# First hand-synchronised Bass version of the fused pre-norm block: causal attention followed by the token-shift channel mix, with split float32r matmuls

A Trainium2 kernel in raw Bass, reviewed for correctness before it was run.

## The reference

~~~python
import numpy as np
import jax
import jax.numpy as jnp
def _softmax(x, axis=-1):
    return jax.nn.softmax(x, axis=axis)
def _gelu(x):
    return jax.nn.gelu(x, approximate=True)
def _silu(x):
    return jax.nn.silu(x)
def _sigmoid(x):
    return jax.nn.sigmoid(x)
def _layernorm(x, axis=-1, eps=1e-05):
    m = jnp.mean(x, axis=axis, keepdims=True)
    v = jnp.var(x, axis=axis, keepdims=True)
    return (x - m) / jnp.sqrt(v + eps)
def _scatter_add(tgt, idx, src, axis=0):
    return tgt.at[idx].add(src)
def _segment_sum(src, seg, n):
    return jax.ops.segment_sum(src, seg, n)
kernel_name = 'mk_seq_preln_d1_jaxref_r4_57722a'
def setup_inputs(seed: int=0):
    np.random.seed(seed)
    _w = jnp.asarray
    def _L0_attn_setup():
        import jax, jax.numpy as jnp
        import numpy as np
        HIDDEN, KEY_DIM, VALUE_DIM = (256, 256, 256)
        BATCH, SEQ = (8, 512)
        key = jax.random.key(seed)
        ks = jax.random.split(key, 9)
        s = lambda fan_in: 1.0 / np.sqrt(fan_in)
        return {'y_all': jax.random.normal(ks[0], (BATCH, SEQ, HIDDEN), dtype=jnp.float32), 'Wq': jax.random.uniform(ks[1], (HIDDEN, KEY_DIM), jnp.float32, -s(HIDDEN), s(HIDDEN)), 'bq': jax.random.uniform(ks[2], (KEY_DIM,), jnp.float32, -s(HIDDEN), s(HIDDEN)), 'Wk': jax.random.uniform(ks[3], (HIDDEN, KEY_DIM), jnp.float32, -s(HIDDEN), s(HIDDEN)), 'bk': jax.random.uniform(ks[4], (KEY_DIM,), jnp.float32, -s(HIDDEN), s(HIDDEN)), 'Wv': jax.random.uniform(ks[5], (HIDDEN, VALUE_DIM), jnp.float32, -s(HIDDEN), s(HIDDEN)), 'bv': jax.random.uniform(ks[6], (VALUE_DIM,), jnp.float32, -s(HIDDEN), s(HIDDEN)), 'Wo': jax.random.uniform(ks[7], (VALUE_DIM, HIDDEN), jnp.float32, -s(VALUE_DIM), s(VALUE_DIM)), 'bo': jax.random.uniform(ks[8], (HIDDEN,), jnp.float32, -s(VALUE_DIM), s(VALUE_DIM))}
    _L0_attn_in = _L0_attn_setup()
    def _L0_ffn_setup():
        import jax, jax.numpy as jnp
        import numpy as np
        DIM = 256
        def _reference_tuple_inner(x, W_r, W_k, W_v, mu_r, mu_k):
            B, T, C = x.shape
            x_prev = jnp.concatenate([jnp.zeros((B, 1, C), x.dtype), x[:, :-1, :]], axis=1)
            xr = mu_r * x + (1.0 - mu_r) * x_prev
            xk = mu_k * x + (1.0 - mu_k) * x_prev
            r = jax.nn.sigmoid(jnp.einsum('btc,dc->btd', xr, W_r))
            k = jnp.einsum('btc,dc->btd', xk, W_k)
            k_act = jnp.square(jax.nn.relu(k))
            out = r * jnp.einsum('btc,dc->btd', k_act, W_v)
            new_state = x[:, -1, :]
            return (out, new_state)
        key = jax.random.key(seed)
        ks = jax.random.split(key, 6)
        B, T, C = (8, 512, DIM)
        x = jax.random.normal(ks[0], (B, T, C), dtype=jnp.float32)
        s = 1.0 / np.sqrt(C)
        W_r = jax.random.uniform(ks[1], (C, C), jnp.float32, -s, s)
        W_k = jax.random.uniform(ks[2], (C, C), jnp.float32, -s, s)
        W_v = jax.random.uniform(ks[3], (C, C), jnp.float32, -s, s)
        mu_r = jax.random.uniform(ks[4], (C,), jnp.float32)
        mu_k = jax.random.uniform(ks[5], (C,), jnp.float32)
        return {'x': x, 'W_r': W_r, 'W_k': W_k, 'W_v': W_v, 'mu_r': mu_r, 'mu_k': mu_k}
    _L0_ffn_in = _L0_ffn_setup()
    _d = {'L0_attn_y_all': _L0_attn_in['y_all'], 'L0_attn_Wq': _L0_attn_in['Wq'], 'L0_attn_bq': _L0_attn_in['bq'], 'L0_attn_Wk': _L0_attn_in['Wk'], 'L0_attn_bk': _L0_attn_in['bk'], 'L0_attn_Wv': _L0_attn_in['Wv'], 'L0_attn_bv': _L0_attn_in['bv'], 'L0_attn_Wo': _L0_attn_in['Wo'], 'L0_attn_bo': _L0_attn_in['bo'], 'L0_ffn_W_r': _L0_ffn_in['W_r'], 'L0_ffn_W_k': _L0_ffn_in['W_k'], 'L0_ffn_W_v': _L0_ffn_in['W_v'], 'L0_ffn_mu_r': _L0_ffn_in['mu_r'], 'L0_ffn_mu_k': _L0_ffn_in['mu_k']}
    _x0 = _d['L0_attn_y_all']
    _d['L0_attn_y_all'] = jax.random.normal(jax.random.fold_in(jax.random.key(seed), 1), (2, 2048, 256), dtype=_x0.dtype)
    del _x0
    return _d
def reference(L0_attn_y_all, L0_attn_Wq, L0_attn_bq, L0_attn_Wk, L0_attn_bk, L0_attn_Wv, L0_attn_bv, L0_attn_Wo, L0_attn_bo, L0_ffn_W_r, L0_ffn_W_k, L0_ffn_W_v, L0_ffn_mu_r, L0_ffn_mu_k):
    def _L0_attn_ref(y_all, Wq, bq, Wk, bk, Wv, bv, Wo, bo):
        import jax, jax.numpy as jnp
        import numpy as np
        HIDDEN, KEY_DIM, VALUE_DIM = (256, 256, 256)
        BATCH, SEQ = (8, 512)
        B, T, H = y_all.shape
        dk = Wq.shape[1]
        q = (y_all @ Wq + bq) / jnp.sqrt(jnp.asarray(dk, y_all.dtype))
        k = y_all @ Wk + bk
        v = y_all @ Wv + bv
        scores = jnp.einsum('bid,bjd->bij', q, k)
        causal = jnp.tril(jnp.ones((T, T), dtype=bool))
        scores = jnp.where(causal, scores, -jnp.inf)
        weights = jax.nn.softmax(scores, axis=-1)
        ctx = jnp.einsum('bij,bjd->bid', weights, v)
        return ctx @ Wo + bo
    def _L0_ffn_ref(x, W_r, W_k, W_v, mu_r, mu_k):
        import jax, jax.numpy as jnp
        import numpy as np
        DIM = 256
        def _reference_tuple_inner(x, W_r, W_k, W_v, mu_r, mu_k):
            B, T, C = x.shape
            x_prev = jnp.concatenate([jnp.zeros((B, 1, C), x.dtype), x[:, :-1, :]], axis=1)
            xr = mu_r * x + (1.0 - mu_r) * x_prev
            xk = mu_k * x + (1.0 - mu_k) * x_prev
            r = jax.nn.sigmoid(jnp.einsum('btc,dc->btd', xr, W_r))
            k = jnp.einsum('btc,dc->btd', xk, W_k)
            k_act = jnp.square(jax.nn.relu(k))
            out = r * jnp.einsum('btc,dc->btd', k_act, W_v)
            new_state = x[:, -1, :]
            return (out, new_state)
        return _reference_tuple_inner(x, W_r, W_k, W_v, mu_r, mu_k)[0]
    x = L0_attn_y_all
    x = x + _L0_attn_ref(_layernorm(x, axis=-1), L0_attn_Wq, L0_attn_bq, L0_attn_Wk, L0_attn_bk, L0_attn_Wv, L0_attn_bv, L0_attn_Wo, L0_attn_bo)
    x = x + _L0_ffn_ref(_layernorm(x, axis=-1), L0_ffn_W_r, L0_ffn_W_k, L0_ffn_W_v, L0_ffn_mu_r, L0_ffn_mu_k)
    return x
_drawn_inputs = setup_inputs
def setup_inputs(seed=0):
    import zlib
    import numpy as np
    out = dict(_drawn_inputs(seed))
    spreads = {}
    factors = {'L0_attn_Wq': 6.078,
     'L0_attn_bq': 8.0,
     'L0_attn_Wk': 6.06,
     'L0_attn_bk': 64.0,
     'L0_ffn_W_r': 3.164,
     'L0_ffn_mu_r': 6.373,
     'L0_attn_bv': 2.752}
    for name, (base, spread) in spreads.items():
        noise = np.random.default_rng([zlib.crc32(name.encode()), seed]).standard_normal(out[name].shape)
        drawn = base * np.exp(spread * noise) if base else spread * noise
        out[name] = jnp.asarray(drawn.astype(out[name].dtype))
    for name, factor in factors.items():
        out[name] = (out[name] * factor).astype(out[name].dtype)
    return out
~~~

## The kernel

A first version; none has passed the check yet.

The kernel runs LayerNorm, causal attention, LayerNorm and channel mix for two sequences of 2048 tokens, in eight groups of 512 tokens spread over all five engines with explicit semaphores. It folds Wk·Wqᵀ and Wv·Wo once, so that each group needs only a key-side and a value-side projection. The key-only bias term becomes an extra column of the value product. Attention is an online softmax over 512-key chunks, with scores, transposes and value products in a three-stage pipeline. Large products use high and low float32r halves in three passes to keep close to fp32 accuracy.

~~~python
import concourse.bass as bass
from concourse import mybir
from contextlib import ExitStack
def attention_channel_mix_block(nc, y, wq, bq, wk, bk, wv, bv, wo, bo, w_r, w_k, w_v, mu_r, mu_k, out):
    f32, f32r = mybir.dt.float32, mybir.dt.float32r
    ALU, ACT = mybir.AluOpType, mybir.ActivationFunctionType
    B, T, C = y.shape
    P = 128
    KC = C // P
    TG = 4
    GW = TG * P
    GB = T // GW
    NG = B * GB
    SCALE = float(C) ** -0.5
    MASKED = -3.0e38
    EPS = 1e-5
    STEPS = [[(c, p) for c in range(g + 1) for p in range(TG)] for g in (G % GB for G in range(NG))]
    FIRST = [sum(len(s) for s in STEPS[:G]) for G in range(NG + 1)]
    def width(G, c, p):
        return (p + 1) * P if c == G % GB else GW
    y_t = y.rearrange("b (n p) c -> p (b n) c", p=P)
    out_t = out.rearrange("b (n p) c -> p (b n) c", p=P)
    ctx = ExitStack()
    with ctx:
        def sb(name, shape, dt=f32):
            return ctx.enter_context(nc.sbuf_tensor(name, shape, dt))
        def sem(name):
            return ctx.enter_context(nc.semaphore(name))
        x_in = sb("x_in", [P, 2, TG, C])
        xhat = sb("xhat", [P, TG, C])
        o_sum = sb("o_sum", [P, TG, C])
        x1 = sb("x1", [P, TG, C])
        h_out = sb("h_out", [P, TG, C])
        sig = sb("sig", [P, TG, C])
        xT_hi, xT_lo = sb("xT_hi", [P, KC, GW], f32r), sb("xT_lo", [P, KC, GW], f32r)
        kT_hi, kT_lo = sb("kT_hi", [P, KC, T], f32r), sb("kT_lo", [P, KC, T], f32r)
        v_hi, v_lo = sb("v_hi", [P, T // P, C], f32r), sb("v_lo", [P, T // P, C], f32r)
        e_row = sb("e_row", [P, T])
        DIAG = [P * (p * (p + 1) // 2) for p in range(TG + 1)]
        e_diag = sb("e_diag", [P, DIAG[TG]])
        e_col = sb("e_col", [P, TG])
        prob = sb("prob", [P, 2, GW])
        pT_hi, pT_lo = sb("pT_hi", [P, 2, GW], f32r), sb("pT_lo", [P, 2, GW], f32r)
        hT = sb("hT", [P, 2, KC, GW + 1])
        mix = sb("mix", [P, 2 * KC, GW])
        mix_hi, mix_lo = sb("mix_hi", [P, 2 * KC, GW], f32r), sb("mix_lo", [P, 2 * KC, GW], f32r)
        act = sb("act", [P, KC, GW])
        act_hi, act_lo = sb("act_hi", [P, KC, GW], f32r), sb("act_lo", [P, KC, GW], f32r)
        wkq_hi, wkq_lo = sb("wkq_hi", [P, KC, C], f32r), sb("wkq_lo", [P, KC, C], f32r)
        wvo_hi, wvo_lo = sb("wvo_hi", [P, KC, C + 2], f32r), sb("wvo_lo", [P, KC, C + 2], f32r)
        ffn_hi, ffn_lo = sb("ffn_hi", [P, 3, KC, C], f32r), sb("ffn_lo", [P, 3, KC, C], f32r)
        cols = sb("cols", [P, 8, KC])
        BQ, BK, BV, MU_R, MU_K, OM_R, OM_K = range(7)
        smalls = sb("smalls", [P, 8])
        bkq = sb("bkq", [P, KC])
        e_const = sb("e_const", [P, 1])
        b_out = sb("b_out", [P, C])
        ident = sb("ident", [P, P])
        minus_half = sb("minus_half", [P, TG])
        stats = sb("stats", [P, TG, 6])
        mean_var = sb("mean_var", [P, TG, 2])
        var_eps = sb("var_eps", [P, TG])
        rstd = sb("rstd", [P, TG])
        stats2 = sb("stats2", [P, TG, 6])
        mean_var2 = sb("mean_var2", [P, TG, 2])
        var_eps2 = sb("var_eps2", [P, TG])
        rstd2 = sb("rstd2", [P, TG])
        row_max = sb("row_max", [P, 2, TG])
        neg_max = sb("neg_max", [P, TG])
        alpha = sb("alpha", [P, TG])
        row_sum = sb("row_sum", [P, TG])
        part_sum = sb("part_sum", [P, TG])
        inv_sum = sb("inv_sum", [P, TG])
        raw_k, raw_q = h_out[:, 0:2, :], h_out[:, 2:4, :]
        raw_v, raw_o = x1[:, 0:2, :], x1[:, 2:4, :]
        raw_ffn = mix[:, 0:3, :].rearrange("p m (k c) -> p m k c", k=KC)
        wkT = act[:, 0, :].rearrange("p (k c) -> p k c", k=KC)
        wqT = act[:, 1, :].rearrange("p (k c) -> p k c", k=KC)
        wvT = prob[:, 1, :].rearrange("p (k c) -> p k c", k=KC)
        bo_rows = sig[:, 0, :]
        bank_s, bank_p, bank_o, bank_g = [
            [ctx.enter_context(nc.psum_tensor(f"{n}{i}", [P, GW], f32)) for i in range(2)] for n in ("S", "PT", "O", "G")]
        ffn_bank = (bank_g[1], bank_s[0], bank_s[1])
        x_loaded = [sem(f"x_loaded{i}") for i in range(2)]
        (w_loaded, col_loaded, ffn_loaded, stored, const_ready, fold_ready, fold_moved, fold_split,
         bias_ready, ffn_ready, ffn_high, ffn_split, om_ready, stat1, var1_ready, eps1_ready, rstd1_ready, xhat_ready, xb_ready,
         xT_ready, xT_high, xT_split, kT_ready, kT_high, kT_split, v_ready, v_high, v_split, ecol_ready,
         e_ready, e_copied, mask_ready, s_ready, s_used, nmax_ready, exp_done, alpha_done, pT_ready, pT_high,
         pT_split, sum_done, inv_ready, o_ready, o_added, x1_ready, stat2, var2_ready, eps2_ready, rstd2_ready,
         h_ready, hT_ready, hT_copied, prev_ready, mu_done, mixed, mix_high, mix_split, k_ready, k_relu,
         squared, act_high, act_split, r_ready, r_exp, sig_plus, sig_ready, ff_ready, ff_used, out_ready) = [sem(n) for n in (
            "w_loaded col_loaded ffn_loaded stored const_ready fold_ready fold_moved fold_split "
            "bias_ready ffn_ready ffn_high ffn_split om_ready stat1 var1_ready eps1_ready rstd1_ready xhat_ready xb_ready "
            "xT_ready xT_high xT_split kT_ready kT_high kT_split v_ready v_high v_split ecol_ready "
            "e_ready e_copied mask_ready s_ready s_used nmax_ready exp_done alpha_done pT_ready pT_high "
            "pT_split sum_done inv_ready o_ready o_added x1_ready stat2 var2_ready eps2_ready rstd2_ready "
            "h_ready hT_ready hT_copied prev_ready mu_done mixed mix_high mix_split k_ready k_relu "
            "squared act_high act_split r_ready r_exp sig_plus sig_ready ff_ready ff_used out_ready").split()]
        block = ctx.enter_context(nc.Block())
        def halves(w):
            return w.rearrange("(k p) c -> p k c", p=P)
        def store(sp, G):
            for i in range(2):
                sp.wait_ge(out_ready, 2 * G + i + 1)
                t = G * TG + 2 * i
                sp.dma_start(out_t[:, t:t + 2, :], h_out[:, 2 * i:2 * i + 2, :]).then_inc(stored, 16)
        @block.sync
        def _(sp):
            sp.dma_start(raw_k, halves(wk)).then_inc(w_loaded, 16)
            sp.dma_start(raw_q, halves(wq)).then_inc(w_loaded, 16)
            sp.dma_start(x_in[:, 0], y_t[:, 0:TG, :]).then_inc(x_loaded[0], 16)
            sp.dma_start(raw_v, halves(wv)).then_inc(w_loaded, 16)
            sp.dma_start(raw_o, halves(wo)).then_inc(w_loaded, 16)
            sp.dma_start(bo_rows, bo.rearrange("(a c) -> a c", a=1).to_broadcast([P, C])).then_inc(w_loaded, 16)
            for i, w in enumerate((w_k, w_r, w_v)):
                sp.dma_start(raw_ffn[:, i], halves(w)).then_inc(ffn_loaded, 16)
            for G in range(1, NG + 1):
                if G < NG:
                    if G >= 2:
                        sp.wait_ge(x1_ready, TG * (G - 1))
                    sp.dma_start(x_in[:, G % 2], y_t[:, G * TG:(G + 1) * TG, :]).then_inc(x_loaded[G % 2], 16)
                if G >= 2:
                    store(sp, G - 2)
            store(sp, NG - 1)
            sp.wait_ge(stored, 32 * NG)
        @block.gpsimd
        def _(pool):
            g = nc.gpsimd
            g.memset(ident[:], 0.0).then_inc(const_ready, 1)
            g.memset(minus_half[:], -0.5).then_inc(const_ready, 1)
            pool.wait_ge(const_ready, 2)
            g.affine_select(out=ident[:], in_=ident[:], compare_op=ALU.not_equal, fill=1.0, base=0,
                            pattern=[[-1, P]], channel_multiplier=1).then_inc(const_ready, 1)
            def rsqrt(mv, ve, rs, ready, eps_done, done, G):
                pool.wait_ge(ready, G + 1)
                g.tensor_scalar(ve[:], mv[:, :, 1], EPS, None, ALU.add).then_inc(eps_done, 1)
                pool.wait_ge(eps_done, G + 1)
                g.tensor_tensor(rs[:], ve[:], minus_half[:], ALU.pow).then_inc(done, 1)
            def add_bias(G):
                pool.wait_ge(xhat_ready, G + 1)
                pool.wait_ge(bias_ready, 1)
                for t in range(TG):
                    last = g.tensor_tensor(x_in[:, G % 2, t, :], x_in[:, G % 2, t, :], b_out[:], ALU.add)
                last.then_inc(xb_ready, 1)
            rsqrt(mean_var, var_eps, rstd, var1_ready, eps1_ready, rstd1_ready, 0)
            add_bias(0)
            def add_and_release(G):
                for i in range(2):
                    pool.wait_ge(ff_used, 2 * G + i + 1)
                    s = slice(2 * i, 2 * i + 2)
                    g.tensor_tensor(h_out[:, s, :], h_out[:, s, :], x1[:, s, :], ALU.add).then_inc(out_ready, 1)
            for G in range(NG):
                pool.wait_ge(e_copied, G + 1)
                e0 = (G % GB) * GW
                for p in range(TG):
                    w = (p + 1) * P
                    g.affine_select(out=e_diag[:, DIAG[p]:DIAG[p] + w], in_=e_row[:, e0:e0 + w],
                                    compare_op=ALU.is_ge, fill=MASKED, base=p * P,
                                    pattern=[[-1, w]], channel_multiplier=1).then_inc(mask_ready, 1)
                if G > 0:
                    add_and_release(G - 1)
                if G + 1 < NG:
                    rsqrt(mean_var, var_eps, rstd, var1_ready, eps1_ready, rstd1_ready, G + 1)
                    add_bias(G + 1)
                rsqrt(mean_var2, var_eps2, rstd2, var2_ready, eps2_ready, rstd2_ready, G)
                for j in range(2 * KC):
                    pool.wait_ge(mix_high, 2 * KC * G + j + 1)
                    g.tensor_tensor(mix_lo[:, j], mix[:, j], mix_hi[:, j].bitcast(f32), ALU.subtract)\
                        .then_inc(mix_split, 1)
                for h in range(KC):
                    pool.wait_ge(act_high, KC * G + h + 1)
                    g.tensor_tensor(act[:, h], act[:, h], act[:, h], ALU.mult).then_inc(squared, 1)
                    pool.wait_ge(squared, KC * G + h + 1)
                    g.tensor_tensor(act_lo[:, h], act[:, h], act_hi[:, h].bitcast(f32), ALU.subtract)\
                        .then_inc(act_split, 1)
            add_and_release(NG - 1)
        @block.scalar
        def _(sc):
            a = nc.scalar
            with nc.allow_non_contiguous_dma(reason="vectors of 256 numbers, once"):
                for i, vec in enumerate((bq, bk, bv, mu_r, mu_k)):
                    sc.dma_start(cols[:, i, :], vec.rearrange("(k p) -> p k", p=P)).then_inc(col_loaded, 16)
            for i, (dst, src) in enumerate(((wkT, bank_g[0]), (wqT, bank_g[1]), (wvT, bank_s[0]))):
                sc.wait_ge(fold_ready, i + 1)
                a.activation(dst, src[:].rearrange("p (k c) -> p k c", k=KC), ACT.Copy).then_inc(fold_moved, 1)
            def high(dst, src, done, **kw):
                a.activation(dst, src, ACT.Copy, **kw).then_inc(done, 1)
            def xT_part(G, h):
                sc.wait_ge(xT_ready, KC * G + h + 1)
                high(xT_hi[:, h], bank_g[h][:], xT_high)
            def kT_part(G, h):
                sc.wait_ge(kT_ready, KC * G + h + 1)
                if G == 0 and h == 0:
                    sc.wait_ge(fold_split, 3)
                g0 = (G % GB) * GW
                a.activation(kT_hi[:, h, g0:g0 + GW], bank_s[h][:], ACT.Identity, bias=bkq[:, h:h + 1]).then_inc(kT_high, 1)
            def v_part(G, t):
                sc.wait_ge(v_ready, TG * G + t + 1)
                high(v_hi[:, (G % GB) * TG + t, :], (bank_p + bank_o)[t][:, 0:C], v_high)
            def e_part(G):
                sc.wait_ge(e_ready, G + 1)
                g0 = (G % GB) * GW
                high(e_row[:, g0:g0 + GW], bank_g[0][:], e_copied)
            for h in range(KC):
                xT_part(0, h)
            sc.wait_ge(fold_ready, 4)
            high(wkq_hi[:], bank_s[1][:].rearrange("p (k c) -> p k c", k=KC), fold_moved, scale=SCALE)
            sc.wait_ge(fold_ready, 5)
            for h in range(KC):
                high(wvo_hi[:, h, 0:C], (bank_o[0], bank_o[1])[h][:, 0:C], fold_moved)
            sc.wait_ge(fold_ready, 6)
            high(wvo_hi[:, :, C:C + 1], bank_p[0][:, 0:KC].rearrange("p (k a) -> p k a", a=1), fold_moved, scale=SCALE)
            for h in range(KC):
                kT_part(0, h)
            for t in range(TG):
                v_part(0, t)
            e_part(0)
            for i in range(3):
                sc.wait_ge(ffn_ready, i + 1)
                high(ffn_hi[:, i], ffn_bank[i][:].rearrange("p (k c) -> p k c", k=KC), ffn_high)
            for G in range(NG):
                steps, base = STEPS[G], FIRST[G]
                n = len(steps)
                for i in range(n + 1):
                    if i < n:
                        c, p = steps[i]
                        w = width(G, c, p)
                        s = base + i
                        sc.wait_ge(nmax_ready, s + 1)
                        acc = row_sum if c == 0 else part_sum
                        a.activation(prob[:, s % 2, 0:w], prob[:, s % 2, 0:w], ACT.Exp, bias=neg_max[:, p:p + 1],
                                     accum_out=acc[:, p:p + 1]).then_inc(exp_done, 1)
                        if c > 0:
                            a.activation(alpha[:, p:p + 1], row_max[:, (c - 1) % 2, p:p + 1], ACT.Exp,
                                         bias=neg_max[:, p:p + 1])
                    if i == n and G + 1 < NG:
                        xT_part(G + 1, 0)
                    if i >= 1:
                        c, p = steps[i - 1]
                        w = width(G, c, p)
                        s = base + i - 1
                        sc.wait_ge(pT_ready, s + 1)
                        high(pT_hi[:, s % 2, 0:w], bank_p[s % 2][:, 0:w], pT_high)
                    if i == n and G + 1 < NG:
                        xT_part(G + 1, 1)
                if G + 1 < NG:
                    for h in range(KC):
                        kT_part(G + 1, h)
                for h in range(KC):
                    sc.wait_ge(hT_ready, KC * G + h + 1)
                    high(hT[:, G % 2, h, 1:GW + 1], bank_g[h][:], hT_copied)
                def mu_part(j):
                    h, mu = j % KC, (MU_K, MU_R)[j // KC]
                    sc.wait_ge(hT_copied, KC * G + h + 1)
                    high(mix[:, j], hT[:, G % 2, h, 1:GW + 1], mu_done, scale=cols[:, mu, h:h + 1])
                def mix_part(j):
                    sc.wait_ge(mixed, 2 * KC * G + j + 1)
                    high(mix_hi[:, j], mix[:, j], mix_high)
                mu_part(0)
                mu_part(1)
                if G + 1 < NG:
                    v_part(G + 1, 0)
                    v_part(G + 1, 1)
                mix_part(0)
                mix_part(1)
                if G + 1 < NG:
                    v_part(G + 1, 2)
                    v_part(G + 1, 3)
                mu_part(2)
                mu_part(3)
                if G + 1 < NG:
                    e_part(G + 1)
                mix_part(2)
                mix_part(3)
                for h in range(KC):
                    sc.wait_ge(k_ready, KC * G + h + 1)
                    a.activation(act[:, h], bank_s[h][:], ACT.Relu).then_inc(k_relu, 1)
                    sc.wait_ge(k_relu, KC * G + h + 1)
                    a.activation(act_hi[:, h], act[:, h], ACT.Square).then_inc(act_high, 1)
                for i in range(2):
                    sc.wait_ge(r_ready, 2 * G + i + 1)
                    a.activation(sig[:, 2 * i:2 * i + 2, :], bank_g[i][:].rearrange("p (t c) -> p t c", c=C),
                                 ACT.Exp, scale=-1.0).then_inc(r_exp, 1)
        @block.vector
        def _(dve):
            v = nc.vector
            def low(dst, src, hi, done):
                v.tensor_tensor(dst, src, hi.bitcast(f32), ALU.subtract).then_inc(done, 1)
            def norm_stats(src, st, mv, t):
                v.bn_stats(st[:, t, :], src).then_inc(stat1 if st is stats else stat2, 1)
            def aggregate(st, mv, stat, done, G):
                dve.wait_ge(stat, TG * (G + 1))
                for t in range(TG):
                    last = v.bn_aggr(mv[:, t, :], st[:, t, :])
                last.then_inc(done, 1)
            def ln1(G, part):
                if part == 0:
                    dve.wait_ge(x_loaded[G % 2], 16 * (G // 2 + 1))
                    for t in range(TG):
                        v.bn_stats(stats[:, t, :], x_in[:, G % 2, t, :]).then_inc(stat1, 1)
                if part == 1:
                    aggregate(stats, mean_var, stat1, var1_ready, G)
                if part == 2:
                    dve.wait_ge(rstd1_ready, G + 1)
                    for t in range(TG):
                        last = v.tensor_scalar(xhat[:, t, :], x_in[:, G % 2, t, :], mean_var[:, t, 0:1],
                                               rstd[:, t:t + 1], ALU.subtract, ALU.mult)
                    last.then_inc(xhat_ready, 1)
            def xT_part(G, h):
                dve.wait_ge(xT_high, KC * G + h + 1)
                low(xT_lo[:, h], bank_g[h][:], xT_hi[:, h], xT_split)
            def kT_part(G, h):
                dve.wait_ge(kT_high, KC * G + h + 1)
                g0 = (G % GB) * GW
                v.scalar_tensor_tensor(kT_lo[:, h, g0:g0 + GW], bank_s[h][:], bkq[:, h:h + 1],
                                       kT_hi[:, h, g0:g0 + GW].bitcast(f32), ALU.add, ALU.subtract).then_inc(kT_split, 1)
            def v_part(G, t):
                dve.wait_ge(v_high, TG * G + t + 1)
                bank, tile = (bank_p + bank_o)[t], (G % GB) * TG + t
                last = v.tensor_scalar(e_col[:, t:t + 1], bank[:, C:C + 1], e_const[:, 0:1], None, ALU.add)
                if t == TG - 1:
                    last.then_inc(ecol_ready, 1)
                low(v_lo[:, tile, :], bank[:, 0:C], v_hi[:, tile, :], v_split)
            ln1(0, 0)
            ln1(0, 1)
            v.memset(wvo_hi[:, :, C:C + 2].bitcast(f32), 0.0).then_inc(om_ready, 1)
            v.memset(wvo_lo[:, :, C:C + 2].bitcast(f32), 0.0).then_inc(om_ready, 1)
            ln1(0, 2)
            dve.wait_ge(col_loaded, 80)
            v.tensor_scalar(cols[:, OM_R:OM_K + 1, :], cols[:, MU_R:MU_K + 1, :], -1.0, 1.0, ALU.mult, ALU.add)\
                .then_inc(om_ready, 1)
            for h in range(KC):
                xT_part(0, h)
            dve.wait_ge(fold_moved, 4)
            v.scalar_tensor_tensor(wkq_lo[:], bank_s[1][:].rearrange("p (k c) -> p k c", k=KC), SCALE,
                                   wkq_hi[:].bitcast(f32), ALU.mult, ALU.subtract).then_inc(fold_split, 1)
            dve.wait_ge(fold_moved, 6)
            for h in range(KC):
                last = v.tensor_tensor(wvo_lo[:, h, 0:C], bank_o[h][:, 0:C], wvo_hi[:, h, 0:C].bitcast(f32), ALU.subtract)
            dve.wait_ge(fold_moved, 7)
            v.scalar_tensor_tensor(wvo_lo[:, :, C:C + 1], bank_p[0][:, 0:KC].rearrange("p (k a) -> p k a", a=1), SCALE,
                                   wvo_hi[:, :, C:C + 1].bitcast(f32), ALU.mult, ALU.subtract).then_inc(fold_split, 1)
            v.tensor_scalar(e_const[:], bank_p[0][:, 2 * KC:2 * KC + 1], SCALE, None, ALU.mult)
            v.tensor_scalar(bkq[:], bank_p[0][:, KC:2 * KC], SCALE, None, ALU.mult).then_inc(fold_split, 1)
            dve.wait_ge(fold_ready, 7)
            v.tensor_tensor(b_out[:], bank_p[1][:, 0:C], bo_rows, ALU.add).then_inc(bias_ready, 1)
            for h in range(KC):
                kT_part(0, h)
            for t in range(TG):
                v_part(0, t)
            for i in range(3):
                dve.wait_ge(ffn_high, i + 1)
                low(ffn_lo[:, i], ffn_bank[i][:].rearrange("p (k c) -> p k c", k=KC), ffn_hi[:, i], ffn_split)
            def out_part(G):
                for i in range(2):
                    dve.wait_ge(ff_ready, 2 * G + i + 1)
                    dve.wait_ge(sig_ready, 2 * G + i + 1)
                    v.tensor_tensor(h_out[:, 2 * i:2 * i + 2, :], bank_g[i][:].rearrange("p (t c) -> p t c", c=C),
                                    sig[:, 2 * i:2 * i + 2, :], ALU.mult).then_inc(ff_used, 1)
            for G in range(NG):
                steps, base = STEPS[G], FIRST[G]
                n = len(steps)
                g = G % GB
                for i in range(n + 2):
                    if i < n:
                        c, p = steps[i]
                        w, s = width(G, c, p), base + i
                        if c == g:
                            dve.wait_ge(mask_ready, TG * G + p + 1)
                            e_s = e_diag[:, DIAG[p]:DIAG[p] + w]
                        else:
                            e_s = e_row[:, c * GW:c * GW + w]
                        dve.wait_ge(s_ready, s + 1)
                        before = MASKED if c == 0 else row_max[:, (c - 1) % 2, p:p + 1]
                        v.tensor_tensor_reduce(out=prob[:, s % 2, 0:w], in0=bank_s[s % 2][:, 0:w], in1=e_s, scale=1.0,
                                               scalar=before, op0=ALU.add, op1=ALU.max,
                                               accum_out=row_max[:, c % 2, p:p + 1]).then_inc(s_used, 1)
                        dve.wait_ge(s_used, s + 1)
                        v.tensor_scalar(neg_max[:, p:p + 1], row_max[:, c % 2, p:p + 1], -1.0, None, ALU.mult)\
                            .then_inc(nmax_ready, 1)
                    if i == 0 and G > 0:
                        out_part(G - 1)
                    if i == n and G + 1 < NG:
                        xT_part(G + 1, 0)
                    if 1 <= i <= n:
                        c, p = steps[i - 1]
                        w, s = width(G, c, p), base + i - 1
                        dve.wait_ge(pT_high, s + 1)
                        low(pT_lo[:, s % 2, 0:w], bank_p[s % 2][:, 0:w], pT_hi[:, s % 2, 0:w], pT_split)
                        if c > 0:
                            v.scalar_tensor_tensor(row_sum[:, p:p + 1], row_sum[:, p:p + 1], alpha[:, p:p + 1],
                                                   part_sum[:, p:p + 1], ALU.mult, ALU.add).then_inc(sum_done, 1)
                    if i == n and G + 1 < NG:
                        xT_part(G + 1, 1)
                    if i >= 2:
                        c, p = steps[i - 2]
                        s = base + i - 2
                        o = bank_o[s % 2][:, 0:C]
                        dve.wait_ge(o_ready, s + 1)
                        if c == 0:
                            v.tensor_copy(o_sum[:, p, :], o).then_inc(o_added, 1)
                        else:
                            v.scalar_tensor_tensor(o_sum[:, p, :], o_sum[:, p, :], alpha[:, p:p + 1], o,
                                                   ALU.mult, ALU.add).then_inc(o_added, 1)
                        if c == g:
                            v.reciprocal(inv_sum[:, p:p + 1], row_sum[:, p:p + 1]).then_inc(inv_ready, 1)
                            dve.wait_ge(inv_ready, TG * G + p + 1)
                            dve.wait_ge(o_added, s + 1)
                            if p == 0:
                                dve.wait_ge(xb_ready, G + 1)
                                if G > 0:
                                    dve.wait_ge(out_ready, 2 * G)
                            v.scalar_tensor_tensor(x1[:, p, :], o_sum[:, p, :], inv_sum[:, p:p + 1],
                                                   x_in[:, G % 2, p, :], ALU.mult, ALU.add).then_inc(x1_ready, 1)
                            dve.wait_ge(x1_ready, TG * G + p + 1)
                            v.bn_stats(stats2[:, p, :], x1[:, p, :]).then_inc(stat2, 1)
                    if G + 1 < NG and 1 <= i <= 3:
                        ln1(G + 1, i - 1)
                aggregate(stats2, mean_var2, stat2, var2_ready, G)
                if g == 0:
                    v.memset(hT[:, G % 2, :, 0:1], 0.0).then_inc(prev_ready, 1)
                else:
                    v.tensor_copy(hT[:, G % 2, :, 0:1], hT[:, (G - 1) % 2, :, GW:GW + 1]).then_inc(prev_ready, 1)
                dve.wait_ge(rstd2_ready, G + 1)
                if G > 0:
                    dve.wait_ge(stored, 32 * G)
                for t in range(TG):
                    last = v.tensor_scalar(h_out[:, t, :], x1[:, t, :], mean_var2[:, t, 0:1], rstd2[:, t:t + 1],
                                           ALU.subtract, ALU.mult)
                last.then_inc(h_ready, 1)
                if G + 1 < NG:
                    for h in range(KC):
                        kT_part(G + 1, h)
                def mix_part(j):
                    h, om = j % KC, (OM_K, OM_R)[j // KC]
                    dve.wait_ge(mu_done, 2 * KC * G + j + 1)
                    v.scalar_tensor_tensor(mix[:, j], hT[:, G % 2, h, 0:GW], cols[:, om, h:h + 1], mix[:, j],
                                           ALU.mult, ALU.add).then_inc(mixed, 1)
                dve.wait_ge(prev_ready, G + 1)
                mix_part(0)
                mix_part(1)
                if G + 1 < NG:
                    for t in range(TG):
                        v_part(G + 1, t)
                mix_part(2)
                mix_part(3)
                for i in range(2):
                    dve.wait_ge(r_exp, 2 * G + i + 1)
                    s = sig[:, 2 * i:2 * i + 2, :]
                    v.tensor_scalar(s, s, 1.0, None, ALU.add).then_inc(sig_plus, 1)
                    dve.wait_ge(sig_plus, 2 * G + i + 1)
                    v.reciprocal(s, s).then_inc(sig_ready, 1)
            out_part(NG - 1)
        @block.tensor
        def _(pe):
            mm = nc.tensor.matmul
            def product(dst, parts):
                last = None
                for n, (a_hi, a_lo, b_hi, b_lo) in enumerate(parts):
                    end = n == len(parts) - 1
                    mm(dst, a_hi, b_hi, start=n == 0, stop=False)
                    mm(dst, a_hi, b_lo, start=False, stop=False)
                    last = mm(dst, a_lo, b_hi, start=False, stop=end)
                return last
            def project(dst, w_hi, w_lo, cols_, x_hi, x_lo):
                return product(dst, [(w_hi[:, k, cols_], w_lo[:, k, cols_], x_hi[:, k, :], x_lo[:, k, :]) for k in range(KC)])
            def xT(G):
                pe.wait_ge(xhat_ready, G + 1)
                if G >= 2:
                    pe.wait_ge(ff_used, 2 * (G - 1))
                for h in range(KC):
                    for t in range(TG):
                        last = nc.tensor.transpose(bank_g[h][:, t * P:(t + 1) * P], xhat[:, t, h * P:(h + 1) * P], ident[:])
                    last.then_inc(xT_ready, 1)
            def kT(G):
                pe.wait_ge(xT_split, KC * (G + 1))
                for h in range(KC):
                    project(bank_s[h][:], wkq_hi, wkq_lo, slice(h * P, (h + 1) * P), xT_hi, xT_lo).then_inc(kT_ready, 1)
            def vv(G):
                if G > 0:
                    pe.wait_ge(o_added, FIRST[G])
                for t in range(TG):
                    rows = slice(t * P, (t + 1) * P)
                    product((bank_p + bank_o)[t][:, 0:C + 2],
                            [(xT_hi[:, k, rows], xT_lo[:, k, rows], wvo_hi[:, k, :], wvo_lo[:, k, :]) for k in range(KC)])\
                        .then_inc(v_ready, 1)
            def e(G):
                pe.wait_ge(ecol_ready, G + 1)
                if G > 0:
                    pe.wait_ge(hT_copied, KC * G)
                for t in range(TG):
                    last = nc.tensor.transpose(bank_g[0][:, t * P:(t + 1) * P], e_col[:, t:t + 1].to_broadcast([P, P]), ident[:])
                last.then_inc(e_ready, 1)
            def hTr(G):
                pe.wait_ge(h_ready, G + 1)
                for h in range(KC):
                    for t in range(TG):
                        last = nc.tensor.transpose(bank_g[h][:, t * P:(t + 1) * P], h_out[:, t, h * P:(h + 1) * P], ident[:])
                    last.then_inc(hT_ready, 1)
            def kk(G):
                pe.wait_ge(mix_split, 2 * KC * G + KC)
                if G + 1 < NG:
                    pe.wait_ge(kT_split, KC * (G + 2))
                for h in range(KC):
                    project(bank_s[h][:], ffn_hi[:, 0], ffn_lo[:, 0], slice(h * P, (h + 1) * P),
                            mix_hi[:, 0:KC], mix_lo[:, 0:KC]).then_inc(k_ready, 1)
            def rr(G):
                pe.wait_ge(mix_split, 2 * KC * (G + 1))
                if G + 1 < NG:
                    pe.wait_ge(e_copied, G + 2)
                for i in range(2):
                    for t in range(2 * i, 2 * i + 2):
                        rows = slice(t * P, (t + 1) * P)
                        last = product(bank_g[i][:, (t % 2) * C:(t % 2 + 1) * C],
                                       [(mix_hi[:, KC + k, rows], mix_lo[:, KC + k, rows], ffn_hi[:, 1, k, :], ffn_lo[:, 1, k, :])
                                        for k in range(KC)])
                    last.then_inc(r_ready, 1)
            def ff(G):
                pe.wait_ge(act_split, KC * (G + 1))
                pe.wait_ge(r_exp, 2 * (G + 1))
                for i in range(2):
                    for t in range(2 * i, 2 * i + 2):
                        rows = slice(t * P, (t + 1) * P)
                        last = product(bank_g[i][:, (t % 2) * C:(t % 2 + 1) * C],
                                       [(act_hi[:, k, rows], act_lo[:, k, rows], ffn_hi[:, 2, k, :], ffn_lo[:, 2, k, :])
                                        for k in range(KC)])
                    last.then_inc(ff_ready, 1)
            pe.wait_ge(const_ready, 3)
            for i, (raw, bank, need) in enumerate(((raw_k, bank_g[0], 32), (raw_q, bank_g[1], 32), (raw_v, bank_s[0], 80))):
                pe.wait_ge(w_loaded, need if i else 80)
                for d in range(KC):
                    for k in range(KC):
                        last = nc.tensor.transpose(bank[:, d * C + k * P:d * C + (k + 1) * P], raw[:, k, d * P:(d + 1) * P], ident[:])
                last.then_inc(fold_ready, 1)
            pe.wait_ge(fold_moved, 3)
            xT(0)
            for h in range(KC):
                for d in range(KC):
                    last = mm(bank_s[1][:, h * C:(h + 1) * C], wkT[:, d, h * P:(h + 1) * P], wqT[:, d, :], start=d == 0, stop=d == KC - 1)
            last.then_inc(fold_ready, 1)
            for h in range(KC):
                for d in range(KC):
                    last = mm(bank_o[h][:, 0:C], wvT[:, d, h * P:(h + 1) * P], raw_o[:, d, :], start=d == 0, stop=d == KC - 1)
            last.then_inc(fold_ready, 1)
            pe.wait_ge(col_loaded, 80)
            for dst, left, vec in ((0, wkT, BQ), (KC, wqT, BK)):
                for h in range(KC):
                    for d in range(KC):
                        last = mm(bank_p[0][:, dst + h:dst + h + 1], left[:, d, h * P:(h + 1) * P], cols[:, vec, d:d + 1],
                                  start=d == 0, stop=d == KC - 1)
            for d in range(KC):
                last = mm(bank_p[0][:, 2 * KC:2 * KC + 1], cols[:, BK, d:d + 1].to_broadcast([P, P]), cols[:, BQ, d:d + 1],
                          start=d == 0, stop=d == KC - 1)
            last.then_inc(fold_ready, 1)
            for d in range(KC):
                last = mm(bank_p[1][:, 0:C], cols[:, BV, d:d + 1].to_broadcast([P, P]), raw_o[:, d, :], start=d == 0, stop=d == KC - 1)
            last.then_inc(fold_ready, 1)
            pe.wait_ge(fold_split, 1)
            kT(0)
            pe.wait_ge(fold_split, 3)
            pe.wait_ge(bias_ready, 1)
            vv(0)
            e(0)
            pe.wait_ge(ffn_loaded, 48)
            for i in range(3):
                if i == 1:
                    pe.wait_ge(kT_split, KC)
                for k in range(KC):
                    for d in range(KC):
                        last = nc.tensor.transpose(ffn_bank[i][:, k * C + d * P:k * C + (d + 1) * P],
                                                   raw_ffn[:, i, d, k * P:(k + 1) * P], ident[:])
                last.then_inc(ffn_ready, 1)
            pe.wait_ge(ffn_split, 3)
            for G in range(NG):
                steps, base = STEPS[G], FIRST[G]
                n, g = len(steps), G % GB
                pe.wait_ge(kT_split, KC * (G + 1))
                if G > 0:
                    pe.wait_ge(k_relu, KC * G)
                for i in range(n + 2):
                    if i < n:
                        c, p = steps[i]
                        s, rows = base + i, slice(p * P, (p + 1) * P)
                        w = max(width(G, c, p), 2 * P)
                        keys = slice(c * GW, c * GW + w)
                        if i >= 2:
                            pe.wait_ge(s_used, s - 1)
                        product(bank_s[s % 2][:, 0:w],
                                [(xT_hi[:, k, rows], xT_lo[:, k, rows], kT_hi[:, k, keys], kT_lo[:, k, keys]) for k in range(KC)])\
                            .then_inc(s_ready, 1)
                    if i == 0 and G > 0:
                        ff(G - 1)
                    if i == n and G + 1 < NG:
                        xT(G + 1)
                    if 1 <= i <= n:
                        c, p = steps[i - 1]
                        s = base + i - 1
                        pe.wait_ge(exp_done, s + 1)
                        if i == 1:
                            pe.wait_ge(v_split, TG * (G + 1))
                        for b in range(width(G, c, p) // P):
                            last = nc.tensor.transpose(bank_p[s % 2][:, b * P:(b + 1) * P], prob[:, s % 2, b * P:(b + 1) * P], ident[:])
                        last.then_inc(pT_ready, 1)
                    if i >= 2:
                        c, p = steps[i - 2]
                        s = base + i - 2
                        pe.wait_ge(pT_split, s + 1)
                        if i >= 4:
                            pe.wait_ge(o_added, s - 1)
                        product(bank_o[s % 2][:, 0:C],
                                [(pT_hi[:, s % 2, b * P:(b + 1) * P], pT_lo[:, s % 2, b * P:(b + 1) * P],
                                  v_hi[:, c * TG + b, :], v_lo[:, c * TG + b, :]) for b in range(width(G, c, p) // P)])\
                            .then_inc(o_ready, 1)
                if G + 1 < NG:
                    kT(G + 1)
                hTr(G)
                if G + 1 < NG:
                    vv(G + 1)
                    e(G + 1)
                kk(G)
                rr(G)
            ff(NG - 1)
_INS = ["L0_attn_y_all", "L0_attn_Wq", "L0_attn_bq", "L0_attn_Wk", "L0_attn_bk", "L0_attn_Wv", "L0_attn_bv", "L0_attn_Wo",
        "L0_attn_bo", "L0_ffn_W_r", "L0_ffn_W_k", "L0_ffn_W_v", "L0_ffn_mu_r", "L0_ffn_mu_k"]
def kernel(**inputs):
    import numpy as _np
    import concourse.bacc as _bacc
    from concourse import mybir as _mybir
    from concourse.bass_utils import run_bass_kernel_spmd as _run
    nc = _bacc.Bacc("TRN2", target_bir_lowering=False, num_devices=1)
    arrays, args = {}, []
    for name in _INS:
        a = _np.ascontiguousarray(inputs[name])
        arrays[f"in_{name}_dram"] = a
        args.append(nc.dram_tensor(f"in_{name}_dram", a.shape, _mybir.dt.from_np(a.dtype), kind="ExternalInput").ap())
    shape = arrays["in_L0_attn_y_all_dram"].shape
    args.append(nc.dram_tensor("out_0_dram", shape, _mybir.dt.float32, kind="ExternalOutput").ap())
    attention_channel_mix_block(nc, *args)
    r = _run(nc, [arrays], core_ids=[0])
    return r.results[0]["out_0_dram"]
~~~

## The check

The check is the build for the chip, then a run in the instruction-level simulator with its race detector on. The run must end, and the outputs must be finite and agree with the reference within bounds. The ways it can end:

A. it passes
B. a data race: two accesses to the same memory (SBUF, PSUM or DRAM) that nothing orders, a PSUM bank conflict among them
C. a semaphore race: a wait that different increments can meet, or an increment or clear that is not ordered with a wait and can change what the wait sees
D. deadlock or hang: instructions wait on each other for ever, whether the build finds the cycle, the simulator stops, or the run times out
E. NaN or inf turns up in an output or on the way
F. wrong values: finite, but they differ from the reference by more than the check allows
G. a read of memory that was never written or still holds another tile's data, or an access out of bounds
H. the build refuses the kernel: no space, an operand or instruction that the hardware rules do not allow, or a check of the builder such as low-precision accumulation
I. the chip stops the program with an error

## The review, before the run

**Space.** The SBUF tensors add up to about 195.7 KB per partition, under the roughly 208 KiB usable. The eight PSUM tensors of `[P, GW]` fp32 take exactly eight banks. About 71 semaphores are used.

**Score banks.** Scores alternate on `bank_s[s % 2]`. Every group has 4(g+1) steps, an even number, so parity is stable. PE waits `s_used >= s - 1`, so step s-2 has been read. At a group's start, `kT_split` and `k_relu` cover the kT and kk uses of these banks.

**bank_p and bank_o.** The transpose for step s follows the `pT_split` wait for step s-2, made one iteration earlier. `bank_o` waits `o_added >= s - 1`. The first two steps are covered by `v_split >= TG * (G + 1)`. `vv` waits `o_added >= FIRST[G]`.

**bank_g.** The order is ff(G-1), xT(G+1), hTr(G), e(G+1), rr(G), ff(G). The guards are `ff_used`, `xT_split` (inside kT), `hT_copied`, `e_copied` and `r_exp`. In the last group xT is absent, but `h_ready` follows `out_part(G-1)` on VectorE. ScalarE and VectorE never read one result unordered, because VectorE waits for the matching `*_high`, or for `fold_moved` in the fold.

**SBUF reuse.**
- `prob`, `pT_hi` and `pT_lo` are protected through `pT_ready` and `pT_high`.
- `x_in` is reloaded only after `x1_ready >= TG * (G - 1)`.
- `x1` waits `out_ready >= 2 * G`, and `h_out` waits `stored >= 32 * G`, the most that can have arrived by then.
- The staging aliases in `h_out`, `x1`, `mix`, `act`, `prob` and `sig` are consumed before their first ordinary write.
- `om_ready` has no waiter. The memsets precede `xhat_ready`, which precedes the PE work behind ScalarE's write of column C.

**Softmax state.** `alpha` carries no semaphore. ScalarE issues it before the pT copy of the same step, and VectorE waits `pT_high` for that step. `row_max` is double-buffered by chunk. The last `row_sum` update is followed by an `inv_ready` self-wait before its reciprocal. Other read-after-writes on one engine have a self-wait or a round trip.

**Semaphores.** The first wait on `w_loaded` is 80, all five DMAs, so the later wait for 32 is harmless. `col_loaded` 80 and `ffn_loaded` 48 are full totals. `x_loaded` is one per slot with one transfer in flight.

**Deadlock.** At a group's end ScalarE interleaves mu, v, mix and e parts. VectorE's mix 0 and 1 need only mu 0 and 1; v_part then releases `ecol_ready`, e and kk. SP issues load G+1 before store G-1. GpSimd's `rsqrt` for G+1 needs VectorE iteration 2, ahead of xT at iteration n ≥ 4. No cycle found.

**Algebra and indices.** wkq is Wk·Wqᵀ with SCALE, `bkq` is SCALE·Wq·bk, and column C holds SCALE·Wk·bq plus `e_const`. The mask keeps j ≤ 128p + partition. Token shift uses column 0 of `hT`, zeroed at g = 0. `DIAG[4]` is 1280, so `e_diag` is in bounds. The 256-column minimum for p = 0 reads keys already written.

**Numerics.** Scores plus -3e38 stay finite, and every row has a valid key. With the enlarged W_r and mu_r, r has a spread near 8.5, so `exp(-r)` does not overflow. Dropping lo·lo is negligible.

**PSUM bits.** Accumulation groups in one bank run one after another. The Trainium skill's PSUM page says `first_mm` clears bits, not data, so finished columns survive.

**Least trusted.** The operand forms deserve the least trust. `v.memset(wvo_hi[:, :, C:C + 2].bitcast(f32), 0.0)` puts fp32-typed zeros into a float32r matmul operand, and column C+1 has no other writer. `tensor_tensor_reduce` takes a per-partition `scalar=before`. GpSimd runs `ALU.pow` on two tensors. Stationary operands are stride-0 broadcasts. A builder rule could refuse any of these. No line shown contradicts them, and zero is exact in either format.

Chances: A 54%, B 9%, C 2%, D 5%, E 2%, F 7%, G 2%, H 18%, I 1%.

Forecast: A.

## The result

The version passed the check.

## Why

The run settles the outcome. The build accepted every operand form, the race detector reported nothing, and the values agreed within bounds. The account below of why comes from the code. Every slip named here is not run.

**Score banks at a group's start.** `kk(G-1)` leaves its result in `bank_s`, ScalarE reads it with Relu, and PE's first score product of group G writes `bank_s[0]`. The other waits between them, such as `mix_split` in `rr`, come from work that ScalarE does before Relu. So `pe.wait_ge(k_relu, KC * G)` is the order. Asking for one group fewer would let PE write a bank that ScalarE is reading.

**Gate banks.** `ff` writes the banks that hold the `rr` result while ScalarE takes `Exp` from them. `pe.wait_ge(r_exp, 2 * (G + 1))` holds PE back for both halves.

**Inside the step pipeline.**
- The prob transpose of step s reuses the `bank_p` slot of step s-2. PE already waited on that step's `pT_split`, one iteration earlier, for its value product.
- `prob[:, s % 2]` is rewritten only after VectorE waited on `pT_high` of step s-2, which follows the transpose.
- Some waits are doubled. When PE reaches `pe.wait_ge(s_used, s - 1)` it has already waited on `exp_done` of step s-2, which follows that same `s_used`. Loosening this one wait would probably change nothing.

**x1.** GpSimd reads `x1` of group G-1 in `add_and_release(G - 1)`, and VectorE overwrites it in group G. The first write is at iteration n-2. For g ≥ 1 with a following group, VectorE has by then passed the `rstd1_ready` wait at iteration 3, which follows the add on GpSimd. For G = 4 (n = 4, write at iteration 2) and G = 7 (no next LayerNorm), `dve.wait_ge(out_ready, 2 * G)` alone orders the two.

**x_in and h_out.** The load of group G reuses the slot of group G-2, whose last reads increment `x1_ready` to 4(G-1), the value waited for. Stores add 2 × 16 per group, so `dve.wait_ge(stored, 32 * G)` is the full total of groups 0 to G-1. No store of group G can have started yet, so no later increment can stand in for a missing one.

**alpha.** It has no semaphore of its own. ScalarE issues it at iteration s and the pT copy of step s one iteration later. VectorE uses `alpha` only after `pT_high` of step s. It is written again four steps later at the earliest, behind `nmax_ready`, after both VectorE reads.

**xT halves.** `xT(G + 1)` is issued at i == n, after the last score product at i == n-1. PE's order therefore keeps the old `xT_hi` and `xT_lo` until every product has read them. The order is doubled: ScalarE and VectorE reach their parts for group G+1 after iteration n-1, where their waits on `nmax_ready` and `s_ready` already follow that last product.

**Values.** The fold gives Wk·Wqᵀ with `bkq` per channel and `e_col` per key, which covers every term of the scores, x·Wq·bk included, which `bkq` carries. The value bias joins the residual because the weights of a row sum to one. The masked fill of -3.0e38 stays finite after the score is added.

**Not settled.** No error size is shown, so the margin is unknown. Nor do we learn whether the low halves are needed, or which doubled waits could go.

## On a chip

A simulator pass leaves open the chip's own arithmetic: nothing shown measures float32r rounding or GpSimd `pow`. A PSUM collision on the chip can end with an error status and wrong data by the PSUM page, and the orders that prevent one here rest on the code and the race detector. Run time is not shown.

## The review in hindsight

The forecast was right. What decided it was checking bank and buffer reuse with counts over all groups, then finding no cycle in the interleaved tail where ScalarE and VectorE alternate mix and v parts. The operand forms, which it trusted least, were accepted by the build.

One step is inexact. It says "The last `row_sum` update is followed by an `inv_ready` self-wait before its reciprocal." That holds for p = 1, 2 and 3. For p = 0 with g ≥ 1, the update is in iteration n-3, and the output work in that iteration belongs to the previous chunk, so there is no `inv_ready` wait. The order comes from `dve.wait_ge(s_used, s + 1)` in iteration n-2, ahead of the reciprocal. The conclusion stands, by another line.

Its step on `s_used >= s - 1` is right, though the earlier `exp_done` wait guards the score banks as well.

## What to carry to other kernels

In a hand-synchronised pipeline, trace each reuse to the nearest wait that really covers it, and work out separately the groups where the usual cover is missing, such as the shortest and the last. For a completion count shared by several DMAs, check that the wait, or an earlier one on the same engine, asks for the full total and that no later increment can stand in for a missing one; the DMA page explains why a partial count does not show which bytes have landed. On VectorE, program order alone does not make a result safe to read in the next VectorE instruction, as its page says, so find the wait between the two for every row of the tile.
